# A change to a kernel

A Trainium2 kernel in raw Bass. Each change is traced through the code before it is run; then its result is given, and at the end why.

## The inputs

From the reference program:

~~~python
kernel_name = 'mk_cond_resid_d2_seqx_r8_90deb9'
~~~

The reference program's inputs, by name, type and shape:

~~~text
x: float32 [2, 512, 128]
cond_64: float32 [2, 64]
fside_16xSxS_0: float32 [16, 512, 512]
mask_BxS_bk0: bool [2, 512]
L0_cond_wt: float32 [8, 128]
L0_cond_wg: float32 [8, 64]
L0_cond_w_gate: float32 [8, 128, 64]
L0_cond_w_up: float32 [8, 128, 64]
L0_cond_w_down: float32 [8, 64, 128]
L0_cond_sw_gate: float32 [128, 128]
L0_cond_sw_up: float32 [128, 128]
L0_cond_sw_down: float32 [128, 128]
L1_cond_g_in: float32 [128]
L1_cond_null_attn_bias: float32 [16]
L1_cond_Wq: float32 [128, 1024]
L1_cond_Wkv: float32 [128, 128]
L1_cond_Wo: float32 [1024, 128]
L1_cond_g_out: float32 [128]
~~~

## The kernel

This version passes the check below. Parts that the changes do not touch are left out, as marked.

~~~python
import concourse.bass as bass
from concourse import mybir
from contextlib import ExitStack
def moe_then_attention_program(nc, x, cond, score_bias, keep_mask, wt, wg, w_gate, w_up, w_down,
                               sw_gate, sw_up, sw_down, g_in, null_bias, w_q, w_kv, w_o, g_out, out):
    f32, f32r, u8 = mybir.dt.float32, mybir.dt.float32r, mybir.dt.uint8
    bf16 = mybir.dt.bfloat16
    ALU, ACT, AX = mybir.AluOpType, mybir.ActivationFunctionType, mybir.AxisListType
    P = 128
    B, S, C = x.shape
    E, G = wg.shape
    M = w_gate.shape[2]
    H = null_bias.shape[0]
    D = w_kv.shape[1] // 2
    QT = S // P
    U = B * QT
    T = B * S
    PAIRS = H // 2
    EP = E // 2
    NM = EP + 1
    SHARED = EP
    NEG = -1.0e30
    EPS = 1e-5
    SLOPE = 0.01
    UNITS = [[(0, 3, 0)], [(0, 2, 0), (0, 0, 3 * P)], [(0, 1, 0), (1, 1, 2 * P)],
             [(1, 3, 0)], [(1, 2, 0), (1, 0, 3 * P)]]
    SLOTS = len(UNITS)
    before = [sum(len(v) for v in UNITS[:i]) for i in range(SLOTS + 1)]
# ... lines 29 to 37 left out
    R = 2 * QT
    ctx = ExitStack()
    with ctx:
        def sb(name, shape, dt=f32):
# ... lines 42 to 44 left out
        x_sb = sb("x_sb", [P, U, C])
# ... lines 46 to 48 left out
        gate_sb = sb("gate_sb", [P, NM, P])
        up_sb = sb("up_sb", [P, NM, P])
        down_sb = sb("down_sb", [P, NM, C])
        wq_sb = sb("wq_sb", [P, PAIRS * P])
        wkv_sb = sb("wkv_sb", [P, 2 * D])
# ... lines 54 to 57 left out
        null_k_row = sb("null_k_row", [P, D])
        null_v_col = sb("null_v_col", [P, 1])
        keep_row = sb("keep_row", [D + 1, T], u8)
        bias_sb = sb("bias_sb", [P, 2, 2, TRI])
        ident = sb("ident", [P, P])
        earlier = sb("earlier", [P, E, E])
# ... lines 64 to 67 left out
        minus_half = sb("minus_half", [P, QT])
        zero_bf = sb("zero_bf", [P, S], bf16)
        place_v = sb("place_v", [P, PAIRS * H])
        xT = sb("xT", [P, T])
        wtT = sb("wtT", [P, E])
        wgT = sb("wgT", [G, E])
        condT = sb("condT", [G, B, P])
        top = sb("top", [P, U])
        logit = sb("logit", [P, U, E])
# ... lines 77 to 88 left out
        hidden = sb("hidden", [P, NM, T])
        x1 = sb("x1", [P, U, C])
        stats = sb("stats", [P, U, 6])
        moments = sb("moments", [P, U, 2])
        var_eps = sb("var_eps", [P, U])
        rstd = sb("rstd", [P, U])
# ... lines 95 to 97 left out
        VW = D + H
        vw = sb("vw", [P, VW])
        null_prod = sb("null_prod", [P, H * D])
        wk_hi = sb("wk_hi", [P, P], f32r)
        wk_lo = sb("wk_lo", [P, P], f32r)
# ... lines 103 to 107 left out
        k_lo = sb("k_lo", [D + 1, T], f32r)
        v_sb = sb("v_sb", [P, U, D])
        neg_null = sb("neg_null", [P, B, H, QT])
        neg_null_now = sb("neg_null_now", [P, B, R])
# ... lines 112 to 114 left out
        q_one = [sb(f"q_one{h}", [D + 1, T], f32r) for h in range(2)]
# ... lines 116 to 127 left out
        null_prob = sb("null_prob", [P, U, H])
        headsT = sb("headsT", [P, T])
        null_out = sb("null_out", [H, C])
        null_probT = sb("null_probT", [H, T])
# ... lines 132 to 138 stand in the diff
        def sems(names, n=None):
            return [sem(x) if n is None else [sem(f"{x}_{i}") for i in range(n)] for x in names.split()]
        const_step, ident_ok, earlier_ok, pick_ok, row_of_ok = sems("const_step ident_ok earlier_ok pick_ok row_of_ok")
        leaky_ok, vw_step, wkv_split_ok, null_prod_ok = sems("leaky_ok vw_step wkv_split_ok null_prod_ok")
        wq_hi_ok, wq_split, rstd_ok, gap_ok, sum_ok = sems("wq_hi_ok wq_split rstd_ok gap_ok sum_ok")
        inv_hi_ok, inv_split_ok, nullp_ok = sems("inv_hi_ok inv_split_ok nullp_ok")
        bias_ok, null_now_ok = sems("bias_ok null_now_ok", 2)
        xT_ps, small_ps, logit_ps, gu_ps, wT_ps, wb_ps, y_ps = sems("xT_ps small_ps logit_ps gu_ps wT_ps wb_ps y_ps")
        xnT_ps, k_ps, v_ps, nout_ps, fin_zero = sems("xnT_ps k_ps v_ps nout_ps fin_zero")
        s_ps, t_ps, pv_ps, invT_ps, wide_ps, wo_ps, npT_ps, fin_ps = sems("s_ps t_ps pv_ps invT_ps wide_ps wo_ps npT_ps fin_ps")
        xT_a, expo_ok, sloped_ok, wTh_ok, xnTh_ok, kh_ok = sems("xT_a expo_ok sloped_ok wTh_ok xnTh_ok kh_ok")
        exp_ok, evac_a, nexp_ok, invT_ok, wide_ok, npT_ok = sems("exp_ok evac_a nexp_ok invT_ok wide_ok npT_ok")
        dve_step, zero_ok, xT_v, small_ok, logit_ok, weight_ok = sems("dve_step zero_ok xT_v small_ok logit_ok weight_ok")
        t1_ok, h_ok, wTl_ok, x1_ok, var_ok, xn_ok, xnTl_ok = sems("t1_ok h_ok wTl_ok x1_ok var_ok xn_ok xnTl_ok")
        wn_ok, kl_ok, v_ok, negnull_ok, mask_ok, place_ok = sems("wn_ok kl_ok v_ok negnull_ok mask_ok place_ok")
        neg_ok, evac_v, inv_ok, head_ok, nout_ok, result_ok = sems("neg_ok evac_v inv_ok head_ok nout_ok result_ok")
        q_ps, qhi_ok, qlo_ok, q_ok = sems("q_ps qhi_ok qlo_ok q_ok", B)
        stored = sem("stored")
        dve_passed, pool_passed = sems("dve_passed pool_passed")
        tiles = lambda a: a.rearrange("b (t p) c -> p (b t) c", p=P)
        bias_view = score_bias.rearrange("h (t p) j -> p h t j", p=P)
        cols = lambda u: slice(u * P, (u + 1) * P)
        half = lambda n: slice(n * S, (n + 1) * S)
        STEPS = [(m, n) for n in range(B) for m in [SHARED] + list(range(EP))]
# ... lines 163 to 165 left out
        def known(p):
            return isinstance(p, int)
# ... lines 168 to 170 left out
        def lagged(p, b, i, slots):
            d = (slots - i + SLOTS - 1) // SLOTS
            step = back(p, b, d)
# ... lines 174 to 197 left out
        def loop(engine, body, ahead=0):
# ... lines 199 to 206 left out
        def _(sp):
# ... lines 208 to 218 left out
            sp.dma_start(wq_sb[:], w_q).then_inc(ld["wq"], 16)
            sp.dma_start(null_k_row[:], cond[0:1, :].broadcast_to([P, D])).then_inc(ld["null"], 16)
            sp.dma_start(null_bias_row[:], null_bias.rearrange("(a h) -> a h", a=1).broadcast_to([P, H])).then_inc(ld["null"], 16)
            sp.dma_start(down_sb[:, SHARED, :], sw_down).then_inc(ld["sdown"], 16)
            sp.dma_start(down_sb[:, 0:EP, :], w_down.rearrange("(e k) m c -> (k m) e c", k=2)).then_inc(ld["down"], 16)
            sp.dma_start(keep_row[D:D + 1, :], keep_mask.rearrange("(a b) s -> a (b s)", a=1)).then_inc(ld["mask"], 16)
            sp.dma_start(g_in_col[:], g_in.rearrange("(c a) -> c a", a=1)).then_inc(ld["norm"], 16)
            sp.dma_start(g_out_row[:], g_out.rearrange("(a c) -> a c", a=1).broadcast_to([P, C])).then_inc(ld["norm"], 16)
            for k in range(2):
                sp.dma_start(null_v_col[k * D:(k + 1) * D, :], cond[1:2, :].rearrange("a d -> d a")).then_inc(ld["null_v"], 16)
# ... lines 229 to 233 left out
            def copy_queries(p, b):
                sp.wait_ge(qhi_ok[b], p + 1)
                sp.wait_ge(qlo_ok[b], p + 1)
                if not known(p) or p > 0:
                    sp.wait_ge(s_ps, SLOTS * ordinal(p - 1, b) + SLOTS)
                for h in range(2):
                    own = slice(h * D, (h + 1) * D)
                    for to, rows, part in ((q_both[h], slice(0, D), q_hi), (q_both[h], slice(D, P), q_lo),
                                           (q_one[h], slice(0, D), q_hi)):
                        sp.dma_start(to[rows, half(b)].bitcast(f32), part[own, half(b)].bitcast(f32)).then_inc(q_ok[b], 16)
            load_bias(0, 0)
# ... lines 245 to 255 stand in the diff
                    sp.wait_ge(neg_ok, NU * ordinal(p, B - 1) + NU)
                    load_bias(p + 2, par)
            loop(nc.sync, body, ahead=1)
# ... lines 259 to 263 left out
        def _(pool):
            steps = [0]
            def step(ins):
                steps[0] += 1
                ins.then_inc(const_step, 1)
                pool.wait_ge(const_step, steps[0])
# ... lines 270 to 273 left out
            pool.affine_select(out=earlier[:], in_=earlier[:], compare_op=ALU.is_gt, fill=0.0, base=0,
                               pattern=[[1, E], [-1, E]], channel_multiplier=0).then_inc(earlier_ok, 1)
            step(pool.memset(pick[:], 0.0))
            for base in (0, -32):
                step(pool.affine_select(out=pick[:], in_=pick[:], compare_op=ALU.not_equal, fill=1.0, base=base,
                                        pattern=[[-2, EP], [-1, 2], [0, M]], channel_multiplier=1))
            pool.tensor_copy(pick_r[:], pick[:]).then_inc(pick_ok, 1)
            def leaky_step(s):
                pool.wait_ge(sloped_ok, s + 1)
# ... lines 283 to 306 stand in the diff
                pool.wait_ge(wq_hi_ok, p + 1)
                stand_alone(pool, pool_passed)
                pool.tensor_tensor(wq_lo[:, par, :], own, wq_hi[:, par, :].bitcast(f32), ALU.subtract).then_inc(wq_split, 1)
            def causal(par, j):
                pool.wait_ge(bias_ld[par], 16 * QT * j + 16 * QT)
                stand_alone(pool, pool_passed)
                for t in range(QT):
                    at = at_t[t] + t * P
# ... lines 315 to 347 stand in the diff
                pool.tensor_tensor(null_gap[:, b, :], neg_max[:, b, :], neg_null_now[:, b, :], ALU.subtract).then_inc(gap_ok, 1)
                if not known(p) or p + 1 < PAIRS:
                    pool.wait_ge(gap_ok, n + 1)
                    stand_alone(pool, pool_passed)
                    pool.tensor_copy(neg_null_now[:, b, :].rearrange("p (h t) -> p h t", h=2),
                                     neg_null[:, b, bass.ds(2 * p + 2, 2), :]).then_inc(null_now_ok[b], 1)
                pool.wait_ge(nexp_ok, n + 1)
                pool.tensor_tensor(full_sum[:, b, :], row_sum[:, b, :], null_exp[:, b, :], ALU.add).then_inc(sum_ok, 1)
# ... lines 356 to 359 left out
                pool.tensor_tensor(inv_split[:, b, R:2 * R], inv_sum[:, b, :], inv_split[:, b, 0:R].bitcast(f32),
                                   ALU.subtract).then_inc(inv_split_ok, 1)
                pool.tensor_tensor(null_prob[:, b * QT:(b + 1) * QT, bass.ds(2 * p, 2)].rearrange("p t h -> p h t"),
                                   null_exp[:, b, :].rearrange("p (h t) -> p h t", h=2),
                                   inv_sum[:, b, :].rearrange("p (h t) -> p h t", h=2), ALU.mult).then_inc(nullp_ok, 1)
            def body(p, par, j):
                if known(p) and p == PAIRS:
                    return
                if not known(p) or p + 1 < PAIRS:
                    causal(1 - par, j + par)
                if not known(p) or p + 2 < PAIRS:
                    pool.wait_ge(q_ps[B - 1], p + 1)
                    stand_alone(pool, pool_passed)
                    split_wq(p + 2, par)
# ... lines 374 to 381 stand in the diff
            nc.scalar.activation(xT[:, half(0)], bank[0][:], ACT.Copy).then_inc(xT_a, 1)
            def gate_step(s):
# ... lines 384 to 386 left out
                nc.scalar.activation(gate[:, s % 2, :], GATE_BANK[s % 2][:], ACT.Relu)
                nc.scalar.activation(sloped[:, s % 2, :], GATE_BANK[s % 2][:], ACT.Relu, scale=-SLOPE).then_inc(sloped_ok, 1)
            act.wait_ge(logit_ok, 1)
            nc.scalar.activation(expo[:], logit[:], ACT.Exp, scale=0.5).then_inc(expo_ok, 1)
            for s in range(len(STEPS)):
                if s == 4:
                    for n in range(B):
                        act.wait_ge(wT_ps, n + 1)
                        nc.scalar.activation(weightT[0:E, half(n)], W_BANK[n][0:E, :], ACT.Copy).then_inc(wTh_ok, 1)
                gate_step(s)
            def tokens_hi(n, psum):
                act.wait_ge(xnT_ps, n + 1)
                nc.scalar.activation(xnT_hi[:, half(n)], psum[:], ACT.Copy, scale=g_in_col[:, 0:1]).then_inc(xnTh_ok, 1)
            def keys_hi(n, psum):
                act.wait_ge(k_ps, n + 1)
                nc.scalar.activation(k_hi[:, half(n)], psum[:], ACT.Copy).then_inc(kh_ok, 1)
            def queries_hi(p, b, psum):
                act.wait_ge(q_ps[b], p + 1)
                if not known(p) or p > 0:
# ... lines 406 to 414 stand in the diff
                    w = (t + 1) * P
                    act.wait_ge(neg_ok, NU * n + before[i] + at + 1)
# ... lines 417 to 421 left out
            def body(p, par, j):
                for b in range(B):
                    for i in range(SLOTS):
# ... lines 425 to 434 left out
                        if not known(p) or p < PAIRS:
                            exp_slot(p, b, i)
                        if i == 2 and (not known(p) or p + 1 < PAIRS):
                            queries_hi(p + 1, b, X_BANK)
# ... lines 439 to 451 stand in the diff
            loop(nc.scalar, body)
        @block.vector
        def _(dve):
            steps = [0]
            def step(ins):
                steps[0] += 1
                ins.then_inc(dve_step, 1)
                dve.wait_ge(dve_step, steps[0])
# ... lines 460 to 465 stand in the diff
            dve.wait_ge(small_ps, 1)
            nc.vector.tensor_copy(wtT[:], bank[2][:, 0:E])
            nc.vector.tensor_copy(wgT[:], bank[2][0:G, E:2 * E])
            nc.vector.tensor_copy(condT[:], bank[2][0:G, 2 * E:2 * E + B].unsqueeze(2).broadcast_to([G, B, P])).then_inc(small_ok, 1)
            dve.wait_ge(logit_ps, 1)
            logits = Y_BANK[1][:, 0:U * E].rearrange("p (u e) -> p u e", e=E)
            wide = lambda a: a.unsqueeze(2).broadcast_to([P, U, E])
            step(nc.vector.reduce_max(top[:], logits, AX.X))
            nc.vector.tensor_tensor(logit[:], logits, wide(top[:]), ALU.subtract).then_inc(logit_ok, 1)
            def t1_step(s):
                m, n = STEPS[s]
# ... lines 477 to 483 stand in the diff
            step(nc.vector.tensor_tensor(score[:], expo[:], wide(total[:]), ALU.mult))
            other = lambda a: a.unsqueeze(2).broadcast_to([P, U, E, E])
            own = lambda a: a.unsqueeze(3).broadcast_to([P, U, E, E])
            four = lambda a: a.rearrange("p u (e f) -> p u e f", f=E)
            nc.vector.tensor_tensor(four(greater[:]), other(score[:]), own(score[:]), ALU.is_gt)
            step(nc.vector.tensor_tensor(four(equal[:]), other(score[:]), own(score[:]), ALU.is_equal))
# ... lines 490 to 500 stand in the diff
            nc.vector.tensor_tensor(weight[:], chosen[:], wide(total[:]), ALU.mult).then_inc(weight_ok, 1)
            t1_step(2)
            t1_step(3)
            for n in range(B):
                dve.wait_ge(wTh_ok, n + 1)
                nc.vector.tensor_tensor(weightT[32:32 + E, half(n)], W_BANK[n][0:E, :],
                                        weightT[0:E, half(n)].bitcast(f32), ALU.subtract).then_inc(wTl_ok, 1)
            def h_step(r):
                m, n = STEPS[WEIGHTED[r]]
# ... lines 510 to 531 stand in the diff
            def queries_lo(p, b, psum):
                dve.wait_ge(qhi_ok[b], p + 1)
                if not known(p) or p > 0:
                    dve.wait_ge(q_ok[b], 96 * p)
                nc.vector.scalar_tensor_tensor(out=q_lo[:, half(b)], in0=psum[:], scalar=float(D) ** -0.5,
                                               in1=q_hi[:, half(b)].bitcast(f32), op0=ALU.mult,
                                               op1=ALU.subtract).then_inc(qlo_ok[b], 1)
            def tokens_lo(n, psum):
                dve.wait_ge(xnTh_ok, n + 1)
                nc.vector.scalar_tensor_tensor(out=xnT_lo[:, half(n)], in0=psum[:], scalar=g_in_col[:, 0:1],
                                               in1=xnT_hi[:, half(n)].bitcast(f32), op0=ALU.mult,
                                               op1=ALU.subtract).then_inc(xnTl_ok, 1)
            def keys_lo(n, psum, made):
                dve.wait_ge(kh_ok, n + 1)
                nc.vector.tensor_tensor(k_lo[0:D, half(n)], psum[0:D, :], k_hi[0:D, half(n)].bitcast(f32),
                                        ALU.subtract).then_inc(kl_ok, 1)
                dve.wait_ge(v_ps, n + 1)
                made = made[:, 0:QT * VW].rearrange("p (u w) -> p u w", w=VW)
                nc.vector.tensor_copy(v_sb[:, n * QT:(n + 1) * QT, :], made[:, :, 0:D]).then_inc(v_ok, 1)
                nc.vector.scalar_tensor_tensor(
# ... lines 552 to 583 stand in the diff
                if any_step(p, b, 1) or i >= 2:
                    dve.wait_ge(exp_ok, NU * n + before[i] - len(UNITS[i - 1]))
                if i == 0:
                    if b == 0:
                        dve.wait_ge(bias_ok[par], QT * j + QT)
                    dve.wait_ge(null_now_ok[b], p + 1)
                stand_alone(dve, dve_passed)
                for h, t, off in UNITS[i]:
                    w = (t + 1) * P
                    r = h * QT + t
                    nc.vector.tensor_tensor_reduce(
                        out=neg_s[:, (b + i) % 2, off:off + w], in0=S_BANK[(b + i) % 2][:, off:off + w],
                        in1=bias_sb[:, par, h, at_t[t]:at_t[t] + w], scale=-1.0, scalar=neg_null_now[:, b, r:r + 1],
                        op0=ALU.add, op1=ALU.min, accum_out=neg_max[:, b, r:r + 1]).then_inc(neg_ok, 1)
# ... lines 598 to 600 left out
            def normalise(p, b):
                dve.wait_ge(pv_ps, len(PIECES) * ordinal(p, b) + len(PIECES))
                dve.wait_ge(wide_ok, ordinal(p, b) + 1)
                nc.vector.tensor_tensor(headsT[:, half(b)], PV_BANK[:], inv_wide[:, b, :], ALU.mult).then_inc(head_ok, 1)
            def last_norm(n):
                own = slice(n * QT, (n + 1) * QT)
                dve.wait_ge(fin_ps, n + 1)
                for u in range(QT):
                    last = nc.vector.bn_stats(stats[:, n * QT + u, :], F_BANK[n][:, cols(u)])
                step(last)
                for u in range(n * QT, (n + 1) * QT):
                    last = nc.vector.bn_aggr(moments[:, u, :], stats[:, u, :])
                step(last)
# ... lines 614 to 620 stand in the diff
                step(last)
                step(nc.vector.tensor_tensor(result[:, own, :], normed[:, own, :],
                                             g_out_row[:].unsqueeze(1).broadcast_to([P, QT, C]), ALU.mult))
                nc.vector.tensor_tensor(result[:, own, :], result[:, own, :], x1[:, own, :], ALU.add).then_inc(result_ok, 1)
            def body(p, par, j):
                for b in range(B):
                    for i in range(SLOTS):
# ... lines 628 to 630 left out
                        if not known(p) or p < PAIRS:
# ... lines 632 to 634 left out
                            evacuate(dve, *done)
                        if one and i == 1:
# ... lines 637 to 649 stand in the diff
                    if known(p) and p == PAIRS and b == 1:
                        last_norm(0)
# ... lines 652 to 656 left out
        def _(pe):
            def mm(o, a, b, start=True, stop=True, loose=False):
                return nc.tensor.matmul(o, a, b, start=start, stop=stop, skip_group_check=loose)
            def three(o, a_hi, a_lo, b_hi, b_lo):
                mm(o, a_hi, b_hi, True, False)
                mm(o, a_lo, b_hi, False, False)
                return mm(o, a_hi, b_lo, False, True)
            pe.wait_ge(ident_ok, 1)
            pe.wait_ge(ld["x"], 16)
            for n in range(B):
                for u in range(QT):
                    last = nc.tensor.transpose(bank[n][:, cols(u)], x_sb[:, n * QT + u, :], ident[:])
                last.then_inc(xT_ps, 1)
            pe.wait_ge(ld["router"], 48)
            nc.tensor.transpose(bank[2][:, 0:E], wt_sb[:], ident[0:E, 0:E])
            nc.tensor.transpose(bank[2][0:G, E:2 * E], wg_sb[:], ident[0:E, 0:E])
            nc.tensor.transpose(bank[2][0:G, 2 * E:2 * E + B], cond_sb[:], ident[0:B, 0:B]).then_inc(small_ps, 1)
            pe.wait_ge(small_ok, 1)
# ... lines 675 to 682 stand in the diff
                if s == 0:
                    pe.wait_ge(ld["sgate"], 16)
                    pe.wait_ge(ld["sup"], 16)
                if s == 1:
# ... lines 687 to 694 stand in the diff
                pe.wait_ge(wTl_ok, B)
# ... lines 696 to 712 stand in the diff
            def queries(p, b, par, psum):
                three(psum[:], wq_hi[:, par, :], wq_lo[:, par, :], xnT_hi[:, half(b)], xnT_lo[:, half(b)]).then_inc(q_ps[b], 1)
            def keys(n, psum):
                three(psum[:], wk_hi[:], wk_lo[:], xnT_hi[:, half(n)], xnT_lo[:, half(n)]).then_inc(k_ps, 1)
            def values_made(n, psum):
                for u in range(QT):
                    own = cols(n * QT + u)
                    last = three(psum[:, u * VW:(u + 1) * VW], xnT_hi[:, own], xnT_lo[:, own], vw_hi[:], vw_lo[:])
                last.then_inc(v_ps, 1)
            for s in range(4):
                gate_up(s)
            pe.wait_ge(weight_ok, 1)
            for n in range(B):
                for u in range(QT):
                    last = nc.tensor.transpose(W_BANK[n][0:E, cols(u)], weight[:, n * QT + u, :], ident[:])
                last.then_inc(wT_ps, 1)
            pe.wait_ge(pick_ok, 1)
# ... lines 730 to 748 stand in the diff
                    pe.wait_ge(q_ok[b], 96 * p + 96)
                if any_step(p, b, 1) or i >= 2:
# ... lines 751 to 789 left out
            def inverse_wide(p, b):
                pe.wait_ge(invT_ok, ordinal(p, b) + 1)
                for t in range(QT):
                    last = mm(X_BANK[:, cols(t)], row_of_r[:, t, :], inv_T[:, b, :])
                last.then_inc(wide_ps, 1)
            def project(p, b):
                pe.wait_ge(head_ok, ordinal(p, b) + 1)
                for u in range(QT):
# ... lines 798 to 806 stand in the diff
            def body(p, par, j):
                for b in range(B):
                    for i in range(SLOTS):
                        one, two = back(p, b, 1), back(p, b, 2)
                        if not known(p) or p < PAIRS:
# ... lines 812 to 819 left out
                        if i == 1 and (not known(p) or p + 1 < PAIRS):
                            pe.wait_ge(wq_split, p + 2)
# ... lines 822 to 828 stand in the diff
                        if i == 3 and one:
                            if not known(p) or p + 1 < PAIRS:
                                pe.wait_ge(qlo_ok[b], p + 2)
                            else:
                                pe.wait_ge(wide_ok, ordinal(p, b) - 1)
# ... lines 834 to 857 stand in the diff
                                last.then_inc(nout_ps, 1)
                            if i == 4:
                                pe.wait_ge(nout_ok, 1)
                                for n in range(B):
                                    mm(F_BANK[n][:], zero_bf[:, 0:P], zero_bf[:], True, False, loose=True).then_inc(fin_zero, 1)
                        if known(p) and p == PAIRS and i == 0:
                            pe.wait_ge(nullp_ok, B * PAIRS - B + b + 1)
                            pe.wait_ge(neg_ok, NU * B * PAIRS)
# ... lines 866 to 893 left out
~~~

## The check

Each version is built for the chip and then run in the instruction-level simulator with its race detector on. The run must end, and the outputs must be finite and agree with the reference within bounds. A version can fail by a data race, a semaphore race, a deadlock, NaN or inf, wrong values, a read of memory that it has not written, or a refusal by the build. The simulator fills memory that was never written with NaN and refuses most reads of bytes that still belong to an earlier tile.

## Change 1, to the kernel above

~~~diff
--- before.py
+++ after.py
@@ -132,7 +132,7 @@
         normed, result = xn, x_sb
         bank = [ctx.enter_context(nc.psum_tensor(f"bank{i}", [P, S], f32)) for i in range(8)]
         S_BANK, T_BANK, PV_BANK, X_BANK, F_BANK = bank[0:2], bank[2:4], bank[4], bank[5], bank[6:8]
-        GATE_BANK, UP_BANK, Y_BANK, W_BANK = bank[0:2], bank[2:4], bank[4:6], bank[6:8]
+        GATE_BANK, UP_BANK, Y_BANK, W_BANK = bank[0:2], bank[2:4], bank[4:8], bank[6:8]
         ld = {n: sem("ld_" + n) for n in ("x", "router", "gate", "up", "down", "sgate", "sup", "sdown",
                                           "wq", "wkv", "wo", "norm", "null", "null_v", "mask")}
         bias_ld = [sem("bias_ld_even"), sem("bias_ld_odd")]
@@ -245,11 +245,10 @@
             sp.dma_start(wo_sb[:].rearrange("p (a c) -> p a c", c=C), w_o.rearrange("(a p) c -> p a c", p=P)).then_inc(ld["wo"], 16)
             load_bias(1, 1)
             copy_queries(0, 0)
+            copy_queries(0, 1)
             def body(p, par, j):
                 if known(p) and p + 1 >= PAIRS:
                     return
-                if known(p) and p == 0:
-                    copy_queries(0, 1)
                 for b in range(B):
                     copy_queries(p + 1, b)
                 if not known(p) or p + 2 < PAIRS:
@@ -283,24 +282,6 @@
                 if s >= 2:
                     pool.wait_ge(t1_ok, s - 1)
                 pool.tensor_tensor(leaky[:, s % 2, :], gate[:, s % 2, :], sloped[:, s % 2, :], ALU.subtract).then_inc(leaky_ok, 1)
-            leaky_step(0)
-            pool.wait_ge(ld["wkv"], 16)
-            for k in range(2):
-                pool.tensor_copy(wk_hi[:, k * D:(k + 1) * D], wkv_sb[:, 0:D]).then_inc(vw_step, 1)
-            leaky_step(1)
-            pool.wait_ge(vw_step, 2)
-            for k in range(2):
-                pool.tensor_tensor(wk_lo[:, k * D:(k + 1) * D], wkv_sb[:, 0:D],
-                                   wk_hi[:, k * D:(k + 1) * D].bitcast(f32), ALU.subtract).then_inc(wkv_split_ok, 1)
-            leaky_step(2)
-            pool.wait_ge(ld["wq"], 16)
-            pool.wait_ge(ld["null"], 32)
-            pool.tensor_tensor(null_prod[:].rearrange("p (h d) -> p h d", d=D), wq_sb[:].rearrange("p (h d) -> p h d", d=D),
-                               null_k_row[:].unsqueeze(1).broadcast_to([P, H, D]), ALU.mult).then_inc(null_prod_ok, 1)
-            leaky_step(3)
-            leaky_step(4)
-            pool.tensor_copy(vw[:, 0:D], wkv_sb[:, D:2 * D]).then_inc(vw_step, 1)
-            leaky_step(5)
             def split_wq(p, par):
                 own = wq_sb[:, bass.ds(p * P, P)]
                 pool.tensor_copy(wq_hi[:, par, :], own).then_inc(wq_hi_ok, 1)
@@ -315,33 +296,48 @@
                     diagonal = bias_sb[:, par, :, at:at + P]
                     pool.affine_select(out=diagonal, in_=diagonal, compare_op=ALU.is_ge, fill=NEG, base=0,
                                        pattern=[[0, 2], [-1, P]], channel_multiplier=1).then_inc(bias_ok[par], 1)
-            def rstd_of(n):
-                pool.wait_ge(var_ok, n + 1)
-                own = slice((n % B) * QT, (n % B + 1) * QT)
-                pool.tensor_tensor(rstd[:, own], var_eps[:, own], minus_half[:], ALU.pow).then_inc(rstd_ok, 1)
+            def rstd_of(count, own):
+                pool.wait_ge(var_ok, count)
+                pool.tensor_tensor(rstd[:, own], var_eps[:, own], minus_half[:, 0:own.stop - own.start], ALU.pow).then_inc(rstd_ok, 1)
+            pool.wait_ge(ld["wkv"], 16)
+            for k in range(2):
+                pool.tensor_copy(wk_hi[:, k * D:(k + 1) * D], wkv_sb[:, 0:D]).then_inc(vw_step, 1)
+            pool.tensor_copy(vw[:, 0:D], wkv_sb[:, D:2 * D]).then_inc(vw_step, 1)
+            pool.wait_ge(vw_step, 2)
+            for k in range(2):
+                pool.tensor_tensor(wk_lo[:, k * D:(k + 1) * D], wkv_sb[:, 0:D],
+                                   wk_hi[:, k * D:(k + 1) * D].bitcast(f32), ALU.subtract).then_inc(wkv_split_ok, 1)
+            pool.wait_ge(ld["wq"], 16)
+            pool.wait_ge(ld["null"], 32)
+            pool.tensor_tensor(null_prod[:].rearrange("p (h d) -> p h d", d=D), wq_sb[:].rearrange("p (h d) -> p h d", d=D),
+                               null_k_row[:].unsqueeze(1).broadcast_to([P, H, D]), ALU.mult).then_inc(null_prod_ok, 1)
+            for s in range(4):
+                leaky_step(s)
             split_wq(0, 0)
+            leaky_step(4)
+            leaky_step(5)
             pool.wait_ge(wn_ok, 1)
             pool.wait_ge(vw_step, 3)
             pool.tensor_copy(vw_hi[:], vw[:]).then_inc(vw_step, 1)
             leaky_step(6)
             pool.wait_ge(vw_step, 4)
             pool.tensor_tensor(vw_lo[:], vw[:], vw_hi[:].bitcast(f32), ALU.subtract).then_inc(wkv_split_ok, 1)
-            leaky_step(7)
+            for s in range(7, len(STEPS)):
+                leaky_step(s)
             split_wq(1, 1)
+            for q in range(2):
+                rstd_of(q + 1, slice(q * QT // 2, (q + 1) * QT // 2))
             step(pool.memset(row_of[:], 0.0))
-            leaky_step(8)
-            rstd_of(0)
             for base in (0, -R):
                 step(pool.affine_select(out=row_of[:], in_=row_of[:], compare_op=ALU.not_equal, fill=1.0, base=base,
                                         pattern=[[-1, QT], [-QT, 2], [0, D]], channel_multiplier=1))
-            leaky_step(9)
+            for q in range(2, 2 * B):
+                rstd_of(q + 1, slice(q * QT // 2, (q + 1) * QT // 2))
             causal(0, 0)
-            pool.wait_ge(negnull_ok, 1)
-            pool.tensor_copy(neg_null_now[:, 0, :].rearrange("p (h t) -> p h t", h=2), neg_null[:, 0, 0:2, :]).then_inc(null_now_ok[0], 1)
-            rstd_of(1)
+            for n in range(B):
+                pool.wait_ge(negnull_ok, n + 1)
+                pool.tensor_copy(neg_null_now[:, n, :].rearrange("p (h t) -> p h t", h=2), neg_null[:, n, 0:2, :]).then_inc(null_now_ok[n], 1)
             pool.tensor_copy(row_of_r[:], row_of[:]).then_inc(row_of_ok, 1)
-            pool.wait_ge(negnull_ok, 2)
-            pool.tensor_copy(neg_null_now[:, 1, :].rearrange("p (h t) -> p h t", h=2), neg_null[:, 1, 0:2, :]).then_inc(null_now_ok[1], 1)
             def inverses(p, b):
                 n = ordinal(p, b)
                 pool.wait_ge(neg_ok, NU * n + NU)
@@ -374,8 +370,8 @@
                 for b in range(B):
                     inverses(p, b)
             loop(nc.gpsimd, body, ahead=1)
-            rstd_of(2)
-            rstd_of(3)
+            for n in range(B):
+                rstd_of(2 * B + n + 1, slice(n * QT, (n + 1) * QT))
         @block.scalar
         def _(act):
             act.wait_ge(xT_ps, 1)
@@ -406,9 +402,12 @@
                     act.wait_ge(q_ok[b], 96 * p)
                 nc.scalar.activation(q_hi[:, half(b)], psum[:], ACT.Copy, scale=float(D) ** -0.5).then_inc(qhi_ok[b], 1)
             act.wait_ge(ld["norm"], 32)
-            tokens_hi(0, bank[4])
-            keys_hi(0, bank[0])
-            queries_hi(0, 0, bank[6])
+            tokens_hi(0, bank[0])
+            keys_hi(0, bank[2])
+            queries_hi(0, 0, bank[4])
+            tokens_hi(1, bank[1])
+            keys_hi(1, bank[3])
+            queries_hi(0, 1, bank[5])
             def exp_slot(p, b, i):
                 n = ordinal(p, b)
                 for at, (h, t, off) in enumerate(UNITS[i]):
@@ -439,13 +438,6 @@
                         if last and i == 0:
                             act.wait_ge(gap_ok, ordinal(*last) + 1)
                             nc.scalar.activation(null_exp[:, last[1], :], null_gap[:, last[1], :], ACT.Exp).then_inc(nexp_ok, 1)
-                        if known(p) and p == 0 and b == 0:
-                            if i == 0:
-                                tokens_hi(1, bank[7])
-                            if i == 1:
-                                keys_hi(1, bank[6])
-                            if i == 2:
-                                queries_hi(0, 1, bank[6])
                         if known(p) and p == PAIRS and i == 0:
                             act.wait_ge(npT_ps, b + 1)
                             nc.scalar.activation(null_probT[:, half(b)], S_BANK[b][0:H, :], ACT.Copy).then_inc(npT_ok, 1)
@@ -460,6 +452,8 @@
             nc.vector.memset(minus_half[:], -0.5)
             nc.vector.memset(zero_bf[:].bitcast(f32), 0.0)
             nc.vector.memset(place_v[:], 0.0)
+            for h in range(2):
+                nc.vector.memset(q_one[h][D:D + 1, :].bitcast(f32), 1.0).then_inc(zero_ok, 1)
             step(nc.vector.memset(weightT[:].bitcast(f32), 0.0))
             dve.wait_ge(xT_ps, 2)
             nc.vector.tensor_copy(xT[:, half(1)], bank[1][:]).then_inc(xT_v, 1)
@@ -477,7 +471,6 @@
                 dve.wait_ge(leaky_ok, s + 1)
                 ins = nc.vector.tensor_tensor(hidden[:, m, half(n)], leaky[:, s % 2, :], UP_BANK[s % 2][:], ALU.mult)
                 ins.then_inc(t1_ok, 1)
-            t1_step(0)
             dve.wait_ge(expo_ok, 1)
             step(nc.vector.reduce_sum(total[:], expo[:], AX.X))
             step(nc.vector.reciprocal(total[:], total[:]))
@@ -490,11 +483,12 @@
             dve.wait_ge(earlier_ok, 1)
             step(nc.vector.tensor_tensor(equal[:], equal[:], earlier[:].rearrange("p e f -> p (e f)").unsqueeze(1)
                                          .broadcast_to([P, U, E * E]), ALU.mult))
-            t1_step(1)
+            t1_step(0)
             step(nc.vector.tensor_tensor(equal[:], equal[:], greater[:], ALU.add))
             step(nc.vector.reduce_sum(rank[:], four(equal[:]), AX.X))
             step(nc.vector.scalar_tensor_tensor(out=chosen[:], in0=rank[:], scalar=1.5, in1=score[:],
                                                 op0=ALU.is_lt, op1=ALU.mult))
+            t1_step(1)
             step(nc.vector.reduce_sum(total[:], chosen[:], AX.X))
             step(nc.vector.tensor_scalar_add(total[:], total[:], 1e-20))
             step(nc.vector.reciprocal(total[:], total[:]))
@@ -510,22 +504,23 @@
                 dve.wait_ge(wb_ps, r + 1)
                 dve.wait_ge(t1_ok, WEIGHTED[r] + 1)
                 nc.vector.tensor_tensor(hidden[:, m, half(n)], hidden[:, m, half(n)], W_BANK[r % 2][:], ALU.mult).then_inc(h_ok, 1)
-            def norm_tokens(n):
-                own = slice(n * QT, (n + 1) * QT)
-                dve.wait_ge(y_ps, n + 1)
-                nc.vector.tensor_tensor(x1[:, own, :], x_sb[:, own, :], Y_BANK[n][:].rearrange("p (u c) -> p u c", c=C),
-                                        ALU.add).then_inc(x1_ok, 1)
-                dve.wait_ge(x1_ok, n + 1)
-                for u in range(n * QT, (n + 1) * QT):
+            def norm_tokens(q):
+                own = slice(q * QT // 2, (q + 1) * QT // 2)
+                tiles_q = range(q * QT // 2, (q + 1) * QT // 2)
+                dve.wait_ge(y_ps, q + 1)
+                made = Y_BANK[q][:, 0:QT // 2 * C].rearrange("p (u c) -> p u c", c=C)
+                nc.vector.tensor_tensor(x1[:, own, :], x_sb[:, own, :], made, ALU.add).then_inc(x1_ok, 1)
+                dve.wait_ge(x1_ok, q + 1)
+                for u in tiles_q:
                     last = nc.vector.bn_stats(stats[:, u, :], x1[:, u, :])
                 step(last)
-                for u in range(n * QT, (n + 1) * QT):
+                for u in tiles_q:
                     last = nc.vector.bn_aggr(moments[:, u, :], stats[:, u, :])
                 step(last)
                 nc.vector.tensor_scalar_add(var_eps[:, own], moments[:, own, 1], EPS).then_inc(var_ok, 1)
-            def scale_tokens(n):
-                dve.wait_ge(rstd_ok, n + 1)
-                for u in range(n * QT, (n + 1) * QT):
+            def scale_tokens(q):
+                dve.wait_ge(rstd_ok, q + 1)
+                for u in range(q * QT // 2, (q + 1) * QT // 2):
                     last = nc.vector.tensor_scalar(xn[:, u, :], x1[:, u, :], moments[:, u, 0:1], rstd[:, u:u + 1],
                                                    ALU.subtract, ALU.mult)
                 last.then_inc(xn_ok, 1)
@@ -552,32 +547,30 @@
                     out=neg_null[:, n].rearrange("p h t -> p t h"), in0=made[:, :, D:VW],
                     scalar=-float(D) ** -0.5, in1=null_bias_row[:].unsqueeze(1).broadcast_to([P, QT, H]),
                     op0=ALU.mult, op1=ALU.subtract).then_inc(negnull_ok, 1)
+            dve.wait_ge(null_prod_ok, 1)
+            nc.vector.reduce_sum(vw[:, D:VW], null_prod[:].rearrange("p (h d) -> p h d", d=D), AX.X).then_inc(wn_ok, 1)
+            dve.wait_ge(ld["mask"], 16)
+            nc.vector.tensor_scalar(k_lo[D:D + 1, :], keep_row[D:D + 1, :], -NEG, NEG, ALU.mult, ALU.add).then_inc(mask_ok, 1)
+            dve.wait_ge(ld["null_v"], 32)
+            for k in range(2):
+                nc.vector.tensor_copy(place_v[k * D:(k + 1) * D, k::H + 2],
+                                      null_v_col[k * D:(k + 1) * D, 0:1].broadcast_to([D, PAIRS])).then_inc(place_ok, 1)
             for r in range(len(WEIGHTED)):
                 if r + 4 < len(STEPS):
                     t1_step(r + 4)
                 h_step(r)
-                if r == 0:
-                    dve.wait_ge(null_prod_ok, 1)
-                    nc.vector.reduce_sum(vw[:, D:VW], null_prod[:].rearrange("p (h d) -> p h d", d=D), AX.X).then_inc(wn_ok, 1)
-                if r == 1:
-                    dve.wait_ge(ld["mask"], 16)
-                    nc.vector.tensor_scalar(k_lo[D:D + 1, :], keep_row[D:D + 1, :], -NEG, NEG, ALU.mult, ALU.add).then_inc(mask_ok, 1)
-                    dve.wait_ge(ld["null_v"], 32)
-                    for k in range(2):
-                        nc.vector.tensor_copy(place_v[k * D:(k + 1) * D, k::H + 2],
-                                              null_v_col[k * D:(k + 1) * D, 0:1].broadcast_to([D, PAIRS])).then_inc(place_ok, 1)
-                if r == 2:
-                    for h in range(2):
-                        nc.vector.memset(q_one[h][D:D + 1, :].bitcast(f32), 1.0).then_inc(zero_ok, 1)
-                if r == 4:
-                    norm_tokens(0)
-                if r == 5:
-                    scale_tokens(0)
-            tokens_lo(0, bank[4])
-            norm_tokens(1)
-            keys_lo(0, bank[0], bank[2])
-            queries_lo(0, 0, bank[6])
-            scale_tokens(1)
+            for q in range(2 * B):
+                norm_tokens(q)
+                if q % 2:
+                    scale_tokens(q - 1)
+                    scale_tokens(q)
+                if q == 1:
+                    tokens_lo(0, bank[0])
+            keys_lo(0, bank[2], bank[6])
+            queries_lo(0, 0, bank[4])
+            tokens_lo(1, bank[1])
+            keys_lo(1, bank[3], bank[7])
+            queries_lo(0, 1, bank[5])
             def score_slot(p, b, i, par, j):
                 n = ordinal(p, b)
                 dve.wait_ge(s_ps, SLOTS * n + i + 1)
@@ -614,7 +607,7 @@
                 nc.vector.tensor_scalar_add(var_eps[:, own], moments[:, own, 1], EPS).then_inc(var_ok, 1)
             def last_scale(n):
                 own = slice(n * QT, (n + 1) * QT)
-                dve.wait_ge(rstd_ok, B + n + 1)
+                dve.wait_ge(rstd_ok, 2 * B + n + 1)
                 for u in range(n * QT, (n + 1) * QT):
                     last = nc.vector.tensor_scalar(normed[:, u, :], F_BANK[n][:, cols(u % QT)], moments[:, u, 0:1],
                                                    rstd[:, u:u + 1], ALU.subtract, ALU.mult)
@@ -637,13 +630,6 @@
                             invert(*one)
                         if i == 2 and (not known(p) or p + 1 < PAIRS):
                             queries_lo(p + 1, b, X_BANK)
-                        if known(p) and p == 0 and b == 0:
-                            if i == 0:
-                                tokens_lo(1, bank[7])
-                            if i == 1:
-                                keys_lo(1, bank[6], bank[7])
-                            if i == 2:
-                                queries_lo(0, 1, bank[6])
                         if known(p) and p == 0 and b == 1 and i == 2:
                             dve.wait_ge(nout_ps, 1)
                             nc.vector.tensor_copy(null_out[:], bank[6][0:H, 0:C]).then_inc(nout_ok, 1)
@@ -675,8 +661,10 @@
             pe.wait_ge(xT_a, 1)
             pe.wait_ge(xT_v, 1)
             for u in range(U):
-                mm(Y_BANK[1][:, u * E:(u + 1) * E], xT[:, cols(u)], wtT[:], True, False)
-                last = mm(Y_BANK[1][:, u * E:(u + 1) * E], condT[:, u // QT, :], wgT[:], False, True)
+                mm(Y_BANK[1][:, u * E:(u + 1) * E], xT[:, cols(u)], wtT[:], True, False, loose=True)
+            for n in range(B):
+                last = mm(Y_BANK[1][:, n * QT * E:(n + 1) * QT * E].rearrange("p (u e) -> p u e", e=E), condT[:, n, :],
+                          wgT[:].unsqueeze(1).broadcast_to([G, QT, E]), False, True, loose=True)
             last.then_inc(logit_ps, 1)
             def gate_up(s):
                 m, n = STEPS[s]
@@ -687,8 +675,10 @@
                     pe.wait_ge(ld["gate"], 16)
                     pe.wait_ge(ld["up"], 16)
                 if s >= 2:
+                    pe.wait_ge(sloped_ok, s - 1)
+                mm(GATE_BANK[s % 2][:], gate_sb[:, m, :], xT[:, half(n)])
+                if s >= 2:
                     pe.wait_ge(t1_ok, s - 1)
-                mm(GATE_BANK[s % 2][:], gate_sb[:, m, :], xT[:, half(n)])
                 mm(UP_BANK[s % 2][:], up_sb[:, m, :], xT[:, half(n)]).then_inc(gu_ps, 1)
             def weights_wide(r):
                 m, n = STEPS[WEIGHTED[r]]
@@ -696,17 +686,18 @@
                 if r >= 2:
                     pe.wait_ge(h_ok, r - 1)
                 mm(W_BANK[r % 2][:], pick_r[:, m, :], weightT[:, half(n)]).then_inc(wb_ps, 1)
-            def down(n):
+            def down(n, part):
                 pe.wait_ge(h_ok, EP * (n + 1))
-                if n == 0:
+                if n == 0 and part == 0:
                     pe.wait_ge(ld["down"], 16)
                     pe.wait_ge(ld["sdown"], 16)
-                for u in range(QT):
+                q = 2 * n + part
+                for u in range(QT // 2):
                     for m in range(NM):
-                        last = mm(Y_BANK[n][:, cols(u)], hidden[:, m, cols(n * QT + u)], down_sb[:, m, :], m == 0, m == NM - 1)
+                        last = mm(Y_BANK[q][:, cols(u)], hidden[:, m, cols(q * QT // 2 + u)], down_sb[:, m, :], m == 0, m == NM - 1)
                 last.then_inc(y_ps, 1)
             def tokensT(n, psum):
-                pe.wait_ge(xn_ok, n + 1)
+                pe.wait_ge(xn_ok, 2 * n + 2)
                 for u in range(QT):
                     last = nc.tensor.transpose(psum[:, cols(u)], xn[:, n * QT + u, :], ident[:])
                 last.then_inc(xnT_ps, 1)
@@ -730,19 +721,28 @@
             for s in range(4, len(STEPS)):
                 gate_up(s)
                 weights_wide(s - 4)
-                if s == 8:
-                    down(0)
             weights_wide(6)
-            tokensT(0, bank[4])
+            down(0, 0)
             weights_wide(7)
-            down(1)
+            down(0, 1)
+            down(1, 0)
+            pe.wait_ge(sloped_ok, len(STEPS))
+            tokensT(0, bank[0])
+            down(1, 1)
+            pe.wait_ge(t1_ok, len(STEPS))
             pe.wait_ge(h_ok, len(WEIGHTED))
             pe.wait_ge(wkv_split_ok, 3)
             pe.wait_ge(wq_split, 1)
             pe.wait_ge(xnTl_ok, 1)
-            keys(0, bank[0])
-            values_made(0, bank[2])
-            queries(0, 0, 0, bank[6])
+            keys(0, bank[2])
+            values_made(0, bank[6])
+            pe.wait_ge(x1_ok, 2 * B)
+            queries(0, 0, 0, bank[4])
+            tokensT(1, bank[1])
+            pe.wait_ge(xnTl_ok, 2)
+            keys(1, bank[3])
+            values_made(1, bank[7])
+            queries(0, 1, 0, bank[5])
             def scores(p, b, i):
                 n = ordinal(p, b)
                 if i == 0:
@@ -798,9 +798,10 @@
                     last = mm(F_BANK[b][:, cols(u)], headsT[:, cols(b * QT + u)], wo_sb[:, bass.ds(p * C, C)],
                               False, False, loose=True)
                 last.then_inc(wo_ps, 1)
-            pe.wait_ge(kl_ok, 1)
-            pe.wait_ge(v_ok, 1)
-            pe.wait_ge(negnull_ok, 1)
+            pe.wait_ge(kl_ok, B)
+            pe.wait_ge(v_ok, B)
+            pe.wait_ge(negnull_ok, B)
+            pe.wait_ge(qlo_ok[0], 1)
             pe.wait_ge(mask_ok, 1)
             pe.wait_ge(zero_ok, 2)
             pe.wait_ge(row_of_ok, 1)
@@ -822,7 +823,7 @@
                             if any_step(p, b, 2):
                                 pe.wait_ge(wide_ok, ordinal(p, b) - 1)
                             else:
-                                pe.wait_ge(x1_ok, 2)
+                                pe.wait_ge(qlo_ok[1], 1)
                             queries(p + 1, b, 1 - par, X_BANK)
                         if i == 2 and two:
                             project(*two)
@@ -834,24 +835,10 @@
                             inverseT(*one)
                         if i == 4 and one:
                             inverse_wide(*one)
-                        if known(p) and p == 0 and b == 0:
-                            if i == 0:
-                                tokensT(1, bank[7])
-                            if i == 1:
-                                pe.wait_ge(xnTl_ok, 2)
-                                pe.wait_ge(qlo_ok[0], 1)
-                                keys(1, bank[6])
-                                values_made(1, bank[7])
-                            if i == 2:
-                                pe.wait_ge(kl_ok, 2)
-                                pe.wait_ge(v_ok, 2)
-                                pe.wait_ge(negnull_ok, 2)
-                                queries(0, 1, 0, bank[6])
                         if known(p) and p == 0 and b == 1:
                             if i == 1:
                                 pe.wait_ge(place_ok, 2)
                                 pe.wait_ge(ld["wo"], 16)
-                                pe.wait_ge(qlo_ok[1], 1)
                                 for a in range(PAIRS):
                                     last = mm(bank[6][0:H, 0:C], place_v[:, a * H:(a + 1) * H], wo_sb[:, a * C:(a + 1) * C],
                                               a == 0, a == PAIRS - 1)
~~~

### Trace

1. The diff, in its order.
- `Y_BANK` grows from `bank[4:6]` to `bank[4:8]` and now overlaps `W_BANK = bank[6:8]`.
- SP: `copy_queries(0, 1)` moves ahead of the loop.
- Pool: the leaky, `wk_hi`/`wk_lo`, `vw`, `null_prod` and `split_wq` work is reordered. `rstd_of` takes a count and a slice, with 4 token quarters, then 2 last ones. `neg_null_now` is filled in a loop.
- ACT: `tokens_hi`, `keys_hi` and `queries_hi` for both halves stand before the loop, on banks 0, 2, 4 and 1, 3, 5.
- DVE: the `q_one` memset moves early, `t1_step(0)` and `t1_step(1)` move later, and `wn_ok`, `mask_ok` and `place_ok` work moves before the r loop. Norm and scale run by quarter. The half-0 and half-1 projections read banks 2, 6, 4 and 3, 7, 5.
- PE: the logit matmuls become eight `start=True` writes, then two wide accumulating ones, all `loose=True`. `gate_up` splits its waits, `down` goes by quarter, and `tokensT`, `keys`, `values_made` and `queries` use new banks. Waits before and in the loop change.

2. Sizes. `bank` is `[P, S]` fp32, and one bank holds 512 fp32, so S=512, QT=4. `UNITS` lists b-independent head 0/1 and tiles 0 to 3, which agrees. B is 2, as the `bank[n]` uses and `W_BANK[n]` show, and `weights_wide(7)` as the last agrees with EP=4, E=8. `STEPS` has 10 entries, `WEIGHTED` 8, U=8, NM=5.

3. Can the early Pool order hang? `leaky_step(2)` and `leaky_step(3)` need `t1_ok` 1 and 2. DVE reaches `t1_step(0)` after `earlier_ok`, which Pool signals before any leaky step, and `t1_step(1)` before `weight_ok`. `leaky_step(5)` needs `t1_ok` 4, given by `t1_step(3)`, ahead of the r loop. `wn_ok` needs `null_prod_ok`, now issued before `leaky_step(0)`. PE stops at `weight_ok` only after `gate_up(3)`, which needs `t1_ok` 2. These cycles do not close into a deadlock.

4. Gate split: `pe.wait_ge(sloped_ok, s - 1)` before the gate matmul. At s=2 it asks for 1, so both Relu reads of `GATE_BANK[0]` for s=0 have finished. The UP matmul still waits `t1_ok` 1. At s=9 the figures are 8 and 8. Both banks are covered.

5. Do `down` and `W_BANK` collide? `down(1, 0)` writes `Y_BANK[2]` = bank 6 after `h_ok` 8. `h_step(6)` and `h_step(7)`, the last readers of banks 6 and 7, are increments 7 and 8. `down(0, 0)` and `down(0, 1)` write banks 4 and 5 after `h_ok` 4, long after DVE read the logits from bank 5. That overlap is closed.

6. Later reuse of banks. `tokensT(0, bank[0])` follows `sloped_ok` 10. `keys(0, bank[2])` follows `t1_ok` 10. Both readers of those banks are finished there.

7. `values_made(0, bank[6])`: who last uses bank 6? `down(1, 0)` wrote `Y_BANK[2]`, bank 6, columns 0 to 255 (two 128-column tiles), with `y_ps` 3. Its reader is `norm_tokens(2)`: `nc.vector.tensor_tensor(x1[:, own, :], x_sb[:, own, :], made, ALU.add).then_inc(x1_ok, 1)`, which makes `x1_ok` 3.

8. Is that read ordered before the new write? DVE order is norm 0, norm 1, scale 0, scale 1, then at q=1 `tokens_lo(0, bank[0])` giving `xnTl_ok` 1, and only then norm 2. PE waits ahead of `values_made` are `sloped_ok` 10, `xn_ok` 2 (scale 0 and 1), `t1_ok` 10, `h_ok` 8, `wkv_split_ok` 3, `wq_split` 1, `xnTl_ok` 1. Every DVE increment among them precedes norm 2. The Pool ones come from `vw_lo` and `split_wq(0, 0)`, earlier still. The wait that would cover it, `pe.wait_ge(x1_ok, 2 * B)`, stands after `values_made(0, bank[6])`.

9. Do the bytes overlap? `values_made` writes `psum[:, u * VW:(u + 1) * VW]` for u=0 to 3. VW = D+H, and D is 64 since two halves fill P, H is 8 by `PAIRS` with `neg_null` per head at least 2, so at least columns 0 to 263 whatever H is. The reader takes columns 0 to 255 of the same bank, all partitions. A PE write and a DVE read of one bank stay unordered; the Trainium skill's PSUM page says two engines on one bank and quadrant at once raise a collision, with no arbitration by the chip. The keys matmuls in between only take time; they order nothing with DVE.

10. The other half: `queries(0, 0, 0, bank[4])` and everything after it follow `x1_ok` 4, so banks 4, 5 and 7 are safe from `norm_tokens`. `tokensT(1, bank[1])` has the gate reads done. `keys(1, bank[3])` has `t1_ok` 10.

11. Logits: eight `mm(Y_BANK[1][:, u * E:(u + 1) * E], ..., True, False, loose=True)` into bank 5, then two accumulating matmuls. The PSUM page states that a start matmul clears the written bits of the whole 2 KiB bank on the quadrants it writes. After u=7 only columns 56 to 63 keep set bits. The n=0 matmul with `False` finds columns 0 to 31 clear and overwrites, losing `xT @ wt` for tiles 0 to 3; n=1 loses it for tiles 4 to 6. Routing of seven tiles would then use the condition term alone. That is a second fault, in the numbers, seen at the final comparison.

12. Loop waits: `kl_ok`, `v_ok`, `negnull_ok` at B and `qlo_ok[0]` 1 precede the scores; `qlo_ok[1]` 1 guards `X_BANK` = bank 5. Score banks 0 and 1 held xnT, and their DVE and ACT reads precede `kl_ok` 2. `rstd_of(2 * B + n + 1, ...)` gives 5 and 6, matching `var_ok` after four quarters, and `last_scale` waits the same counts.

13. Weighing. Two faults stand: the unordered bank 6 pair of step 8 and the cleared bits of step 11. The race detector sees the bank 6 pair during the run, in any schedule, because no wait joins `x1_ok` 3 to the PE write. The wrong logits would appear only in the compared outputs after the end. A data race is forecast as the first failure.

Verdict before the run: it fails with a data race (chance of passing: 4 in 100).

### Result

The version failed with a data race.

~~~text
PsumBankConflict: PSUM bank conflict (core 0): PE WRITE(bank6) and the earlier DVE READ(bank6) both use PSUM bank 6, partitions 0-31, and nothing orders them: the earlier instruction is DVE instruction #67 and engine PE is only synchronized with DVE instructions through #66.
Prior Instruction I-1360 : DVE TensorTensor wait:S[y_ps]>=3 out=[dt.float32@x1_set+512:[[1024, 128], [1, 256]]] in=[dt.float32@x_sb_set+512:[[1024, 128], [1, 256]], dt.float32@bank6_set:[[512, 128], [1, 256]]] op=AluOpType.add  update:S[x1_ok]++1
Current Instruction I-2073 :  PE Matmult out=[dt.float32@bank6_set:[[512, 128], [1, 80]]] in=[dt.float32r@vw_hi_set:[[80, 128], [1, 80]], dt.float32r@xnT_hi_set:[[1024, 128], [1, 128]]] start_tensor_calc=True stop_tensor_calc=False tile_size=(128, 128) tile_position=(0, 0) 
~~~

## Trying a fix

Steps 7 to 9 found this: I-1360, DVE #67, is the `x1_ok` 3 read; I-2073 is the first `values_made(0, bank[6])` matmul, with PE synchronized through #66. The existing wait must precede it. Step 11's cleared logit bits need each wide start matmul followed by its own accumulations.

~~~diff
--- before.py
+++ after.py
@@ -661,9 +661,9 @@
             pe.wait_ge(xT_a, 1)
             pe.wait_ge(xT_v, 1)
-            for u in range(U):
-                mm(Y_BANK[1][:, u * E:(u + 1) * E], xT[:, cols(u)], wtT[:], True, False, loose=True)
             for n in range(B):
-                last = mm(Y_BANK[1][:, n * QT * E:(n + 1) * QT * E].rearrange("p (u e) -> p u e", e=E), condT[:, n, :],
-                          wgT[:].unsqueeze(1).broadcast_to([G, QT, E]), False, True, loose=True)
+                mm(Y_BANK[1][:, n * QT * E:(n + 1) * QT * E].rearrange("p (u e) -> p u e", e=E), condT[:, n, :],
+                   wgT[:].unsqueeze(1).broadcast_to([G, QT, E]), True, False, loose=True)
+                for u in range(n * QT, (n + 1) * QT):
+                    last = mm(Y_BANK[1][:, u * E:(u + 1) * E], xT[:, cols(u)], wtT[:], False, True, loose=True)
             last.then_inc(logit_ps, 1)
             def gate_up(s):
@@ -736,6 +736,6 @@
             pe.wait_ge(xnTl_ok, 1)
             keys(0, bank[2])
+            pe.wait_ge(x1_ok, 2 * B)
             values_made(0, bank[6])
-            pe.wait_ge(x1_ok, 2 * B)
             queries(0, 0, 0, bank[4])
             tokensT(1, bank[1])
~~~

`x1_ok` 4 orders both late norm reads before bank 6 is reused. It cannot deadlock: `down(1, 1)` has already been issued, and DVE needs no later PE result for norm 3. Each logit half now starts wide and finishes before the next start clears bits, keeping two wide condition matmuls. The remaining risk is a hidden fault in left-out waits or in a later bank reuse, which the first stop concealed; a pass is likely. Chance of passing: 85 in 100.

The patched version passed the check.

The run confirms both hunks together, in the simulator and not on a chip; neither was tested alone. The moved wait cures the race but over-orders: `values_made(0, bank[6])` can no longer overlap the `x1` add of norm 3, which reads bank 7. "The existing wait must precede it" is false, since a wait for 3 there suffices. "Need each wide start matmul" is too strong: by the PSUM page, starting only at `u == 0` in the old order would also serve.

## Why change 1 failed

The deciding rule, from the message and the Trainium skill's PSUM page, is that two engines on one bank and quadrant need an order. A chip would not arbitrate: an overlap raises `PSUM_COLLISION`, and the colliding reads mostly return wrong data. The keys matmuls may leave the add time to finish, but nothing guarantees it; not run. The original kernel kept normalisation on banks 4 and 5 and put these values in `bank[2]`.

The trace in hindsight. The forecast was right. Step 8 decided it, by finding that every wait before `values_made` is met by events ahead of norm 2. Step 9 is false in "H is 8": I-2073 writes 80 columns, VW is 80, so with D=64 H is 16, and the four tiles cover columns 0 to 319. Its bound of 0 to 263 still holds, so the overlap stands. The failing run settles the bank 6 pair. It does not settle step 11, since it stopped before any values were compared, and the patched version changed the logit order as well. By the PSUM page that second fault is likely real: eight `start=True` matmuls in one bank leave only columns 56 to 63 set. The patched version does not have it: each half's wide matmul starts and its four tiles accumulate before the next start, whose cleared bits no longer matter to the finished half.

To carry over. When a change lets a result bank be shared with a later matmul, find the last reader of that bank on each other engine and check that a wait on that reader's own increment, or on an event ordered after that read, stands before the first new write, not after it.
